# A change to a kernel

A Trainium2 kernel in raw Bass. Each change is traced through the code before it is run; then its result is given, and at the end why.

## The inputs

From the reference program:

~~~python
kernel_name = 'mk_seq_postln_d1_jaxref_r4_a786d5'
_drawn_inputs = setup_inputs
def setup_inputs(seed: int=0):
    np.random.seed(seed)
    _w = jnp.asarray
    def _L0_attn_setup():
        import jax, jax.numpy as jnp
        import numpy as np
        B, N, E, H = (2, 512, 256, 16)
        D = E // H
        LN_EPS = 1e-05
        key = jax.random.key(seed)
        k1, k2 = jax.random.split(key)
        x = jax.random.normal(k1, (B, N, E), dtype=jnp.float32)
        gamma = jnp.ones((E,), dtype=jnp.float32)
        beta = jnp.zeros((E,), dtype=jnp.float32)
        w_qkv = jax.random.normal(k2, (3 * E, E), dtype=jnp.float32) * E ** (-0.5)
        return {'x': x, 'gamma': gamma, 'beta': beta, 'w_qkv': w_qkv}
    _L0_attn_in = _L0_attn_setup()
    def _L0_ffn_setup():
        import jax, jax.numpy as jnp
        import numpy as np
        D_IN, D_HID = (256, 1024)
        def _ternary(key, shape):
            return jax.random.randint(key, shape, -1, 2).astype(jnp.float32)
        def _tlin(x, w, s):
            return jnp.einsum('bsi,oi->bso', x, w) * s
        key = jax.random.key(seed)
        ks = jax.random.split(key, 12)
        inv = lambda fan: 1.0 / np.sqrt(fan).astype(np.float32)
        return {'x': jax.random.normal(ks[0], (4, 512, D_IN), dtype=jnp.float32), 'w1_w': _ternary(ks[1], (D_HID, D_IN)), 'w1_s': jax.random.uniform(ks[2], (D_HID,), dtype=jnp.float32) * inv(D_IN), 'w2_w': _ternary(ks[3], (D_HID, D_IN)), 'w2_s': jax.random.uniform(ks[4], (D_HID,), dtype=jnp.float32) * inv(D_IN), 'h1_w': _ternary(ks[5], (D_HID, D_HID)), 'h1_s': jax.random.uniform(ks[6], (D_HID,), dtype=jnp.float32) * inv(D_HID), 'h2_w': _ternary(ks[7], (D_HID, D_HID)), 'h2_s': jax.random.uniform(ks[8], (D_HID,), dtype=jnp.float32) * inv(D_HID), 'w3_w': _ternary(ks[9], (D_IN, D_HID)), 'w3_s': jax.random.uniform(ks[10], (D_IN,), dtype=jnp.float32) * inv(D_HID)}
    _L0_ffn_in = _L0_ffn_setup()
    _d = {'L0_attn_x': _L0_attn_in['x'], 'L0_attn_gamma': _L0_attn_in['gamma'], 'L0_attn_beta': _L0_attn_in['beta'], 'L0_attn_w_qkv': _L0_attn_in['w_qkv'], 'L0_ffn_w1_w': _L0_ffn_in['w1_w'], 'L0_ffn_w1_s': _L0_ffn_in['w1_s'], 'L0_ffn_w2_w': _L0_ffn_in['w2_w'], 'L0_ffn_w2_s': _L0_ffn_in['w2_s'], 'L0_ffn_h1_w': _L0_ffn_in['h1_w'], 'L0_ffn_h1_s': _L0_ffn_in['h1_s'], 'L0_ffn_h2_w': _L0_ffn_in['h2_w'], 'L0_ffn_h2_s': _L0_ffn_in['h2_s'], 'L0_ffn_w3_w': _L0_ffn_in['w3_w'], 'L0_ffn_w3_s': _L0_ffn_in['w3_s']}
    _x0 = _d['L0_attn_x']
    _d['L0_attn_x'] = jax.random.normal(jax.random.fold_in(jax.random.key(seed), 1), (1, 4096, 256), dtype=_x0.dtype)
    del _x0
    return _d
def setup_inputs(seed=0):
    import zlib
    import numpy as np
    out = dict(_drawn_inputs(seed))
    spreads = {'L0_attn_gamma': (1.0, 0.2), 'L0_attn_beta': (0.0, 0.1)}
    factors = {'L0_ffn_w1_w': 8.0,
     'L0_ffn_w1_s': 8.0,
     'L0_ffn_w2_w': 8.0,
     'L0_ffn_w2_s': 8.0,
     'L0_ffn_h1_w': 8.0,
     'L0_ffn_h1_s': 8.0,
     'L0_ffn_h2_w': 8.0,
     'L0_ffn_h2_s': 8.0,
     'L0_ffn_w3_w': 8.0,
     'L0_ffn_w3_s': 8.0}
    for name, (base, spread) in spreads.items():
        noise = np.random.default_rng([zlib.crc32(name.encode()), seed]).standard_normal(out[name].shape)
        drawn = base * np.exp(spread * noise) if base else spread * noise
        out[name] = jnp.asarray(drawn.astype(out[name].dtype))
    for name, factor in factors.items():
        out[name] = (out[name] * factor).astype(out[name].dtype)
    return out
~~~

## The kernel

This version passes the check below. Parts that the changes do not touch are left out, as marked.

~~~python
import concourse.bass as bass
from concourse import mybir
from contextlib import ExitStack
fp32 = mybir.dt.float32
fp32r = mybir.dt.float32r
bf16 = mybir.dt.bfloat16
ALU = mybir.AluOpType
ACT = mybir.ActivationFunctionType
AX = mybir.AxisListType
S, E, H, FF = 4096, 256, 16, 1024
D = E // H
P = 128
EC, FC = E // P, FF // P
QB = 512
NJ = S // QB
TI = QB // P
G, GH = 4, 4
GE = GH * D
EPS = 1e-5
MASK = -1e30
VW = 32
ROWS = 4 * D
MROW = P - 2
NST, NMX, NPB = 3, 3, 2
AV_AFTER = 3
NQ = 4
def tiles_of(j):
    return TI * (j + 1)
TBASE = [sum(tiles_of(i) for i in range(j)) for j in range(NJ + 1)]
NT = TBASE[NJ]
def max_unit(j, n):
# ... lines 32 to 34 left out
NEXT = NJ
def units_of(J):
    return GH * TI * (J % NJ + 1)
class Plan:
    def __init__(self, steps, preps, maxima, lead):
# ... lines 40 to 43 left out
        self.units, at = {}, 0
        for j in steps:
            T = tiles_of(j)
# ... lines 47 to 64 left out
        if steps:
            self.misc.append(("acc", NJ - 1))
    def prep_count(self, J):
        return 1 + list(self.preps).index(J)
    def max_count(self, J):
        return 1 + self.maxima.index(J)
    def stages(self, j, t):
        return self.prep_at.get((j, t)), self.units[j, t]
LEAD = [0, 8, 12, 16, 20, 24, 0, 0]
NEXT_MAX_AT = 14
WITHIN = {J: (J - 2, 1) for J in range(2, NJ)}
START = Plan([], {NEXT: None, NEXT + 1: None}, [NEXT], LEAD)
GROUP = Plan(range(NJ), {**WITHIN, NEXT: (NJ - 1, 6), NEXT + 1: (NJ - 1, 10)}, list(range(1, NEXT + 1)), LEAD)
LAST = Plan(range(NJ), WITHIN, list(range(1, NJ)), LEAD)
def block_kernel(nc, x, gamma, beta, wqkv, w1, s1, w2, s2, h1w, h1s, h2w, h2s, w3, s3, out):
    with ExitStack() as ctx:
        def sb(name, shape, dt=fp32):
            return ctx.enter_context(nc.sbuf_tensor(name, shape, dt))
        xres = sb("xres", [P, S // P, E])
        ident = sb("ident", [P, P])
        eps = sb("eps", [P, 1])
        banks = [ctx.enter_context(nc.psum_tensor(f"bank{i}", [P, 512], fp32)) for i in range(8)]
        with ExitStack() as own:
            def sba(name, shape, dt=fp32):
                return own.enter_context(nc.sbuf_tensor(name, shape, dt))
            xnT = sba("xnT", [P, EC, S])
            KS = sba("KS", [P, GH, S], fp32r)
            QS = sba("QS", [P, NQ, GH, QB], fp32r)
            V = sba("V", [P, S // P, GH, VW])
            qscale = sba("qscale", [P, 1])
            mask = sba("mask", [P, P], bf16)
            ident16 = sba("ident16", [P, P], bf16)
            normalise(nc, x, gamma, beta, xres, ident, eps, xnT, KS, QS, V, qscale, mask, ident16, banks)
            attend(nc, wqkv, xres, ident, xnT, KS, QS, V, qscale, mask, ident16, banks)
        feed_forward(nc, w1, s1, w2, s2, h1w, h1s, h2w, h2s, w3, s3, out, xres, ident, eps, banks)
def clear(nc, sems):
    for s in sems:
        nc.gpsimd.sem_clear(s)
    nc.all_engine_barrier()
def normalise(nc, x, gamma, beta, xres, ident, eps, xnT, KS, QS, V, qscale, mask, ident16, banks):
    with ExitStack() as ctx:
        def sem(name):
            return ctx.enter_context(nc.semaphore(name))
        def sb(name, shape, dt=fp32):
            return ctx.enter_context(nc.sbuf_tensor(name, shape, dt))
        xn = sb("xn", [P, 2, TI, E])
        gb = sb("gb", [P, 2, EC])
        stats = sb("stats", [P, TI, 6])
        mv = sb("mv", [P, TI, 2])
        std = sb("std", [P, TI, 1])
        rstd = sb("rstd", [P, TI, 1])
# ... lines 116 to 126 left out
        block = ctx.enter_context(nc.Block())
        @block.sync
        def _(sp):
            sp.dma_start(gb[:, 0, :], gamma).then_inc(const_load, 16)
            sp.dma_start(gb[:, 1, :], beta).then_inc(const_load, 16)
            for c in range(NJ):
                sp.dma_start(xres[:, TI * c:TI * (c + 1), :],
                             x[0, QB * c:QB * (c + 1), :].rearrange("(t p) e -> p t e", p=P)).then_inc(x_load[c], 16)
        @block.gpsimd
        def _(pool):
            pool.memset(ident[:, :], 0.0).then_inc(zeroed, 1)
            pool.memset(mask[:, :], 0.0).then_inc(zeroed, 1)
            pool.memset(eps[:, :], EPS).then_inc(consts, 1)
            pool.memset(qscale[:, :], float(D) ** -0.5).then_inc(zeroed, 1)
            pool.wait_ge(zeroed, 3)
            pool.affine_select(out=ident[:, :], in_=ident[:, :], compare_op=ALU.not_equal, fill=1.0, base=0,
                               pattern=[[-1, P]], channel_multiplier=1).then_inc(consts, 1)
            pool.affine_select(out=mask[:, :], in_=mask[:, :], compare_op=ALU.is_ge, fill=MASK, base=0,
                               pattern=[[-1, P]], channel_multiplier=1).then_inc(consts, 1)
            pool.affine_select(out=qscale[:, :], in_=qscale[:, :], compare_op=ALU.is_gt, fill=1.0, base=GE,
                               pattern=[[0, 1]], channel_multiplier=-1).then_inc(consts, 1)
            pool.memset(V[:, :, :, :], 0.0).then_inc(zeroed, 1)
            pool.wait_ge(zeroed, 4)
            pool.memset(V[:, :, :, D:D + 1], 1.0).then_inc(consts, 1)
            pool.wait_ge(consts, 5)
            pool.memset(KS[ROWS:P, :, :].bitcast(fp32), 0.0).then_inc(zeroed, 1)
            pool.wait_ge(zeroed, 5)
            pool.memset(QS[ROWS:P, :, :, :].bitcast(fp32), 0.0).then_inc(zeroed, 1)
            pool.wait_ge(zeroed, 6)
            low = KS[P - 32:P, :, :]
            pool.affine_select(out=low, in_=low.bitcast(fp32), compare_op=ALU.is_gt, fill=1.0, base=MROW - (P - 32),
                               pattern=[[0, GH], [0, S]], channel_multiplier=-1).then_inc(consts, 1)
        @block.scalar
        def _(act):
            act.wait_ge(const_load, 32)
            def deviation(c):
                act.wait_ge(stat_done, 2 * TI * (c + 1))
                act.activation(std[:, :, :], mv[:, :, 1:2], ACT.Sqrt, bias=eps[:, :]).then_inc(std_done, 1)
            act.wait_ge(consts, 1)
            deviation(0)
            for c in range(NJ):
                if c < NJ - 1:
                    deviation(c + 1)
                for f in range(EC):
                    act.wait_ge(xnt_ready, EC * c + f + 1)
                    act.activation(xnT[:, f, QB * c:QB * (c + 1)], banks[(EC * c + f) % 4][:, :], ACT.Identity,
                                   scale=gb[:, 0, f:f + 1], bias=gb[:, 1, f:f + 1]).then_inc(xnt_done, 1)
        @block.vector
        def _(dve):
            for c in range(NJ):
                base = 2 * TI * c
                dve.wait_ge(x_load[c], 16)
                for i in range(TI):
                    dve.bn_stats(stats[:, i, :], xres[:, TI * c + i, :]).then_inc(stat_done, 1)
                dve.wait_ge(stat_done, base + TI)
                for i in range(TI):
                    dve.bn_aggr(mv[:, i, :], stats[:, i, :]).then_inc(stat_done, 1)
                dve.wait_ge(std_done, c + 1)
                dve.reciprocal(rstd[:, :, :], std[:, :, :]).then_inc(rstd_done, 1)
                dve.wait_ge(rstd_done, c + 1)
                if c >= 2:
                    dve.wait_ge(xnt_ready, EC * (c - 1))
                for i in range(TI):
                    dve.tensor_scalar(xn[:, c % 2, i, :], xres[:, TI * c + i, :], mv[:, i, 0:1], rstd[:, i, :],
                                      ALU.subtract, ALU.mult).then_inc(xn_done, 1)
            dve.wait_ge(consts, 2)
            dve.tensor_copy(ident16[:, :], ident[:, :]).then_inc(cast_done, 1)
        @block.tensor
        def _(pe):
            pe.wait_ge(consts, 2)
            for c in range(NJ):
                pe.wait_ge(xn_done, TI * (c + 1))
                for f in range(EC):
                    n = EC * c + f
                    if n >= 4:
                        pe.wait_ge(xnt_done, n - 3)
                    for i in range(TI):
                        last = pe.transpose(banks[n % 4][:, P * i:P * (i + 1)],
                                            xn[:, c % 2, i, P * f:P * (f + 1)], ident[:, :])
                    last.then_inc(xnt_ready, 1)
def attend(nc, wqkv, xres, ident, xnT, KS, QS, V, qscale, mask, ident16, banks):
    with ExitStack() as ctx:
        sems = []
        def sem(name):
            sems.append(ctx.enter_context(nc.semaphore(name)))
            return sems[-1]
        def sb(name, shape, dt=fp32):
            return ctx.enter_context(nc.sbuf_tensor(name, shape, dt))
        PR = sb("PR", [P, NPB, GH, QB])
        wg = sb("wg", [P, EC, 3 * GE])
        qk_hi = sb("qk_hi", [P, QB], fp32r)
        qk_lo = sb("qk_lo", [P, QB], fp32r)
        acc_sb = sb("acc_sb", [P, QB])
        pm = sb("pm", [P, GH * TI, NJ])
        rowmax = sb("rowmax", [P, GH * TI])
        mneg = sb("mneg", [P, 2, GH * TI], fp32r)
        mrow = sb("mrow", [2 * GH * TI, P], fp32r)
        recip = sb("recip", [P, TI, GH, 1])
        attn = sb("attn", [P, TI, GH, D])
        ST, MX, ACC, MISC = banks[0:NST], banks[NST:NST + NMX], banks[6], banks[7]
        wg_load = sem("wg_load")
        qk_ready = sem("qk_ready")
        hi_done = sem("hi_done")
        lo_done = sem("lo_done")
        stacked = sem("stacked")
        v_ready = sem("v_ready")
        v_done = sem("v_done")
        mx_ready = sem("mx_ready")
        mx_done = sem("mx_done")
        rowmax_done = sem("rowmax_done")
        mneg_hi = sem("mneg_hi")
        mneg_done = sem("mneg_done")
        mt_ready = sem("mt_ready")
        mrow_done = sem("mrow_done")
        max_stacked = sem("max_stacked")
        st_ready = sem("st_ready")
        exp_done = sem("exp_done")
        masked = sem("masked")
        av_done = sem("av_done")
        acc_done = sem("acc_done")
        at_ready = sem("at_ready")
        recip_done = sem("recip_done")
        attn_done = sem("attn_done")
        res_done = sem("res_done")
        def st_count(j, t, h):
            return GH * (TBASE[j] + t) + h + 1
        def st_bank(j, t, h):
            return ST[(st_count(j, t, h) - 1) % NST]
        def tile_count(j, t):
            return TBASE[j] + t + 1
        def program(g, plan):
            block = ctx_g.enter_context(nc.Block())
            @block.sync
            def _(sp):
                def load_weights():
                    if NJ - 1 in plan.preps:
                        sp.wait_ge(v_ready, plan.prep_count(NJ - 1))
                    sp.dma_start(wg[:, :, :], wqkv[bass.ds(g + 1, 1), :, :].rearrange("o p (c f) -> p (o c) f", c=EC))\
                      .then_inc(wg_load, 16)
                def stack(j, part, rows_q, rows_k):
                    for r in rows_q:
                        for h in range(GH):
                            sp.dma_start(QS[r * D:(r + 1) * D, j % NQ, h, :].bitcast(fp32),
                                         part[h * D:(h + 1) * D, :].bitcast(fp32)).then_inc(stacked, 16)
                    for r in rows_k:
                        for h in range(GH):
                            sp.dma_start(KS[r * D:(r + 1) * D, h, QB * j:QB * (j + 1)].bitcast(fp32),
                                         part[GE + h * D:GE + (h + 1) * D, :].bitcast(fp32)).then_inc(stacked, 16)
                def stack_block(J):
                    sp.wait_ge(hi_done, plan.prep_count(J))
                    stack(J % NJ, qk_hi, (0, 2), (0, 1))
                    sp.wait_ge(lo_done, plan.prep_count(J))
                    stack(J % NJ, qk_lo, (1, 3), (2, 3))
                def stack_max(J):
                    j = J % NJ
                    sp.wait_ge(mrow_done, plan.max_count(J))
                    for part in range(2):
                        sp.dma_start(QS[MROW + part:MROW + part + 1, j % NQ, :, :].bitcast(fp32),
                                     mrow[part * GH * TI:(part + 1) * GH * TI, :].bitcast(fp32)).then_inc(max_stacked, 16)
                if not plan.steps:
                    load_weights()
                    for J in plan.preps:
                        stack_block(J)
                    for J in plan.maxima:
                        stack_max(J)
                for j in plan.steps:
                    for t in range(tiles_of(j)):
                        if (j, t) == (NJ - 2, 0) and NEXT in plan.preps:
                            load_weights()
                        prepared, units = plan.stages(j, t)
                        if prepared:
                            stack_block(prepared)
                        for J, n in units:
                            if n == units_of(J) - 1:
                                stack_max(J)
                if NEXT in plan.preps:
                    sp.wait_ge(wg_load, 16)
                sp.wait_ge(stacked, 16 * 32 * len(plan.preps))
                sp.wait_ge(max_stacked, 32 * len(plan.maxima))
            @block.gpsimd
            def _(pool):
                for j in plan.steps:
                    for i in range(TI):
                        t = TI * j + i
                        pool.wait_ge(exp_done, st_count(j, t, GH - 1))
                        diag = PR[:, t % NPB, :, P * i:P * (i + 1)]
                        pool.affine_select(out=diag, in_=diag, compare_op=ALU.is_ge, fill=0.0, base=0,
                                           pattern=[[0, GH], [1, P]], channel_multiplier=-1).then_inc(masked, 1)
            @block.scalar
            def _(act):
                def prepare(J):
                    j, count = J % NJ, plan.prep_count(J)
                    act.wait_ge(qk_ready, count)
                    if count > 1:
                        act.wait_ge(stacked, 16 * 32 * (count - 1))
                    act.activation(qk_hi[:, :], MISC[:, :], ACT.Copy, scale=qscale[:, :]).then_inc(hi_done, 1)
                    act.wait_ge(v_ready, count)
                    act.activation(V[:, TI * j:TI * (j + 1), :, 0:D],
                                   MISC[:, 0:TI * GE].rearrange("p (i h d) -> p i h d", i=TI, h=GH),
                                   ACT.Copy).then_inc(v_done, 1)
                def copy_max(J):
                    count = plan.max_count(J)
                    act.wait_ge(mt_ready, count)
                    if count > 1:
                        act.wait_ge(max_stacked, 32 * (count - 1))
                    act.activation(mrow[:, :], MISC[0:2 * GH * TI, 0:P], ACT.Copy).then_inc(mrow_done, 1)
                def copy_acc(j):
                    act.wait_ge(av_done, tile_count(j, tiles_of(j) - 1))
                    if j >= 1:
                        act.wait_ge(at_ready, j)
                    act.activation(acc_sb[:, :], ACC[:, :], ACT.Copy).then_inc(acc_done, 1)
                if not plan.steps:
                    for J in plan.preps:
# ... lines 340 to 342 left out
                for j in plan.steps:
                    for t in range(tiles_of(j)):
                        prepared, units = plan.stages(j, t)
                        off = max(0, P * (t - TI * j))
                        for h in range(GH):
                            act.wait_ge(st_ready, st_count(j, t, h))
                            if h == 0 and tile_count(j, t) > NPB:
                                act.wait_ge(av_done, tile_count(j, t) - NPB)
# ... lines 351 to 359 left out
            def _(dve):
                def split(J):
                    count = plan.prep_count(J)
                    dve.wait_ge(hi_done, count)
                    if count > 1:
                        dve.wait_ge(stacked, 16 * 32 * (count - 1))
                    dve.scalar_tensor_tensor(out=qk_lo[:, :], in0=MISC[:, :], scalar=qscale[:, :],
                                             in1=qk_hi[:, :].bitcast(fp32), op0=ALU.mult, op1=ALU.subtract)\
                       .then_inc(lo_done, 1)
                def maximum(J, n):
                    h, i, c, width = max_unit(J % NJ, n)
                    v = plan.base[J] + n
                    dve.wait_ge(mx_ready, v + 1)
                    dve.reduce_max(pm[:, h * TI + i, c:c + 1], MX[v % NMX][:, 0:width], AX.X).then_inc(mx_done, 1)
                def row_maximum(J):
                    j, count = J % NJ, plan.max_count(J)
                    dve.wait_ge(mx_done, plan.base[J] + units_of(J))
                    dve.tensor_reduce(rowmax[:, :], pm[:, :, 0:j + 1], axis=AX.X, op=ALU.max).then_inc(rowmax_done, 1)
                    dve.wait_ge(rowmax_done, count)
                    if count > 1:
                        dve.wait_ge(mt_ready, count - 1)
                    dve.tensor_scalar(mneg[:, 0, :], rowmax[:, :], -1.0, None, ALU.mult).then_inc(mneg_hi, 1)
                    dve.wait_ge(mneg_hi, count)
                    dve.scalar_tensor_tensor(out=mneg[:, 1, :], in0=rowmax[:, :], scalar=-1.0,
                                             in1=mneg[:, 0, :].bitcast(fp32), op0=ALU.mult, op1=ALU.subtract)\
                       .then_inc(mneg_done, 1)
                def attention_out(j):
                    dve.wait_ge(at_ready, j + 1)
                    sums = MISC[:, :].rearrange("p (i h w) -> p i h w", i=TI, h=GH)
                    dve.reciprocal(recip[:, :, :, :], sums[:, :, :, D:D + 1]).then_inc(recip_done, 1)
                    dve.wait_ge(recip_done, j + 1)
                    dve.tensor_tensor(attn[:, :, :, :], sums[:, :, :, 0:D],
                                      recip[:, :, :, :].broadcast_to([P, TI, GH, D]), ALU.mult).then_inc(attn_done, 1)
                    dve.wait_ge(attn_done, j + 1)
                    own = xres[:, TI * j:TI * (j + 1), bass.ds(g * GE, GE)]
                    dve.tensor_tensor(own, own, attn[:, :, :, :].rearrange("p i h d -> p i (h d)"), ALU.add)\
                       .then_inc(res_done, 1)
                if not plan.steps:
                    for J in plan.preps:
                        split(J)
                    for J, n in plan.rest:
                        maximum(J, n)
                    for J in plan.maxima:
                        row_maximum(J)
                for j in plan.steps:
                    for t in range(tiles_of(j)):
                        prepared, units = plan.stages(j, t)
                        for J, n in units:
                            maximum(J, n)
                            if n == units_of(J) - 1:
                                row_maximum(J)
                        if t == 0 and j > 0:
                            attention_out(j - 1)
                        if prepared:
                            split(prepared)
                if plan.steps:
                    attention_out(NJ - 1)
            @block.tensor
            def _(pe):
                def misc_free(kind, j):
                    at = plan.misc.index((kind, j))
                    if at == 0:
                        return
                    kind, j = plan.misc[at - 1]
                    if kind == "qk":
                        pe.wait_ge(lo_done, plan.prep_count(j))
                    if kind == "v":
                        pe.wait_ge(v_done, plan.prep_count(j))
                    if kind == "max":
                        pe.wait_ge(mrow_done, plan.max_count(j))
                    if kind == "acc":
                        pe.wait_ge(attn_done, j + 1)
                def project(J):
# ... lines 433 to 436 left out
                    for c in range(EC):
                        last = pe.matmul(MISC[:, :], wg[:, c, 0:2 * GE], xnT[:, c, QB * j:QB * (j + 1)],
                                         start=(c == 0), stop=(c == EC - 1))
                    last.then_inc(qk_ready, 1)
                    misc_free("v", J)
                    for i in range(TI):
                        at = QB * j + P * i
                        for c in range(EC):
                            last = pe.matmul(MISC[:, GE * i:GE * (i + 1)], xnT[:, c, at:at + P],
                                             wg[:, c, 2 * GE:3 * GE], start=(c == 0), stop=(c == EC - 1))
                    last.then_inc(v_ready, 1)
                def maximum(J, n):
                    j = J % NJ
                    h, i, c, width = max_unit(j, n)
                    v = plan.base[J] + n
                    if n == 0 and J in plan.preps:
                        pe.wait_ge(stacked, 16 * 32 * plan.prep_count(J))
                    if v >= NMX:
                        pe.wait_ge(mx_done, v - NMX + 1)
# ... lines 456 to 458 left out
                    if diagonal:
                        last = pe.matmul(MX[v % NMX][:, width - P:width], ident16[:, :], mask[:, :],
                                         start=False, stop=True)
                    last.then_inc(mx_ready, 1)
                def transpose_max(J):
                    misc_free("max", J)
# ... lines 465 to 475 left out
                def product(j, t):
# ... lines 477 to 482 left out
                    if t >= TI * j:
                        pe.wait_ge(masked, t + 1)
                    pe.wait_ge(exp_done, st_count(j, t, GH - 1))
                    for h in range(GH):
                        last = pe.matmul(ACC[VW * h:VW * (h + 1), off:QB], V[:, t, h, :], PR[:, t % NPB, h, off:QB],
                                         start=(t == 0), stop=(t == tiles_of(j) - 1))
                    last.then_inc(av_done, 1)
                def transpose_acc(j):
                    misc_free("acc", j)
                    pe.wait_ge(acc_done, j + 1)
                    for i in range(TI):
                        last = pe.transpose(MISC[:, P * i:P * (i + 1)], acc_sb[:, P * i:P * (i + 1)], ident[:, :])
                    last.then_inc(at_ready, 1)
                if not plan.steps:
                    for J in plan.preps:
# ... lines 498 to 518 left out
                    product(j, tiles_of(j) - 1)
                if plan.steps:
                    transpose_acc(NJ - 1)
        with ExitStack() as ctx_g:
            program(-1, START)
        clear(nc, sems)
        with nc.Fori(0, G - 1) as g:
            with ExitStack() as ctx_g:
                program(g, GROUP)
            clear(nc, sems)
        with ExitStack() as ctx_g:
            program(G - 1, LAST)
def feed_forward(nc, w1, s1, w2, s2, h1w, h1s, h2w, h2s, w3, s3, out, xres, ident, eps, banks):
    with ExitStack() as ctx:
        sems = []
        def sem(name, kept=False):
            s = ctx.enter_context(nc.semaphore(name))
            if not kept:
                sems.append(s)
            return s
        def sb(name, shape, dt=fp32):
            return ctx.enter_context(nc.sbuf_tensor(name, shape, dt))
        w1_sb = sb("w1_sb", [P, EC, FF])
        w2_sb = sb("w2_sb", [P, EC, FF])
        h1_sb = sb("h1_sb", [P, FC, FF])
        h2_sb = sb("h2_sb", [P, FC, FF])
        w3_sb = sb("w3_sb", [P, FC, E])
        s_sb = sb("s_sb", [P, 4, FC])
        s3_sb = sb("s3_sb", [P, E])
        x1 = sb("x1", [P, 2, TI, E])
        x1T = sb("x1T", [P, 2, EC, QB])
        hid = sb("hid", [P, 3, FC, QB])
        gate = sb("gate", [P, 2, QB])
        stats = sb("ff_stats", [P, TI, 6])
        mv = sb("ff_mv", [P, TI, 2])
        std = sb("ff_std", [P, TI, 1])
        rstd = sb("ff_rstd", [P, TI, 1])
        ystats = sb("y_stats", [P, TI, 6])
        ymv = sb("y_mv", [P, TI, 2])
        ystd = sb("y_std_sb", [P, TI, 1])
        yrstd = sb("y_rstd_sb", [P, TI, 1])
        y = sb("y", [P, 2, TI, E])
        o_sb = sb("o_sb", [P, 2, TI, E])
        NR = 6
        RING, TB = banks[0:NR], banks[6:8]
        NS, NY = 2 * TI, 3 * TI
        w_load = [sem(f"w_load{i}", kept=True) for i in range(5)]
        s_load = sem("s_load", kept=True)
        x1_stat = sem("x1_stat")
        x1_std = sem("x1_std")
        x1_rstd = sem("x1_rstd")
        y_std = sem("y_std")
        y_rstd = sem("y_rstd")
        x1_done = sem("x1_done")
        x1t_ready = sem("x1t_ready")
        x1t_done = sem("x1t_done")
        glu_ready = sem("glu_ready")
        silu_done = sem("silu_done")
        glu_done = sem("glu_done")
        hid_ready = sem("hid_ready")
        gelu_done = sem("gelu_done")
        y_ready = sem("y_ready")
        y_done = sem("y_done")
        y_stat = sem("y_stat")
        o_done = sem("o_done")
        stored = sem("stored")
# ... lines 585 to 587 left out
            def _(sp):
                for T in range(2):
                    sp.wait_ge(o_done, T + 1)
                    sp.dma_start(out_v[bass.ds(2 * b + T, 1), :, :, :].rearrange("o p t e -> p (o t) e"),
                                 o_sb[:, T, :, :]).then_inc(stored, 16)
                sp.wait_ge(stored, 32)
            @block.scalar
            def _(act):
                def copy_x1T(T):
                    for f in range(EC):
                        act.wait_ge(x1t_ready, EC * T + f + 1)
                        act.activation(x1T[:, T, f, :], TB[f][:, :], ACT.Copy).then_inc(x1t_done, 1)
                def std_x1(T):
                    act.wait_ge(x1_stat, NS * (T + 1))
                    act.activation(std[:, :, :], mv[:, :, 1:2], ACT.Sqrt, bias=eps[:, :]).then_inc(x1_std, 1)
                def std_y(T):
                    act.wait_ge(y_stat, NY * (T + 1))
                    act.activation(ystd[:, :, :], ymv[:, :, 1:2], ACT.Sqrt, bias=eps[:, :]).then_inc(y_std, 1)
# ... lines 606 to 685 left out
                def transpose_x1(T):
                    pe.wait_ge(x1_done, TI * (T + 1))
                    for f in range(EC):
                        for i in range(TI):
                            last = pe.transpose(TB[f][:, P * i:P * (i + 1)], x1[:, T, i, P * f:P * (f + 1)],
                                                ident[:, :])
                        last.then_inc(x1t_ready, 1)
# ... lines 693 to 731 left out
            def _(sp):
                for v, s in enumerate((s1, s2, h1s, h2s)):
                    sp.dma_start(s_sb[:, v, :], s).then_inc(s_load, 16)
                sp.dma_start(s3_sb[:, :], s3.rearrange("(o e) -> o e", o=1).broadcast_to([P, E])).then_inc(s_load, 16)
                for n, (dst, src) in enumerate(((w1_sb, w1), (w2_sb, w2), (h1_sb, h1w), (h2_sb, h2w), (w3_sb, w3))):
                    sp.dma_start(dst[:, :, :], src.rearrange("(c p) f -> p c f", p=P)).then_inc(w_load[n], 16)
                sp.wait_ge(s_load, 16 * 5)
                for n in range(5):
                    sp.wait_ge(w_load[n], 16)
        out_v = out.rearrange("o (b t p) e -> b p (o t) e", p=P, t=TI)
# ... lines 742 to 745 left out
_OUTS = [((1, S, E), "float32")]
def kernel(**inputs):
# ... lines 748 to 752 left out
    wqkv = _np.ascontiguousarray(w.transpose(1, 4, 3, 0, 2).reshape(G, P, EC * 3 * GE))
    def by_chunk(v):
        return _np.asarray(v).reshape(-1, P).T
# ... lines 756 to 766 left out
    for name, a in laid.items():
        a = _np.ascontiguousarray(a)
        arrays[f"in_{name}_dram"] = a
        args.append(nc.dram_tensor(f"in_{name}_dram", a.shape, _mybir.dt.from_np(a.dtype), kind="ExternalInput").ap())
    for i, (shape, dtype) in enumerate(_OUTS):
        args.append(nc.dram_tensor(f"out_{i}_dram", shape, _mybir.dt.from_np(_np.dtype(dtype)), kind="ExternalOutput").ap())
# ... lines 773 to 776 left out
~~~

## The check

Each version is built for the chip and then run in the instruction-level simulator with its race detector on. The run must end, and the outputs must be finite and agree with the reference within bounds. A version can fail by a data race, a semaphore race, a deadlock, NaN or inf, wrong values, a read of memory that it has not written, or a refusal by the build. The simulator fills memory that was never written with NaN and refuses most reads of bytes that still belong to an earlier tile.

## Change 1, to the kernel above

~~~diff
--- before.py
+++ after.py
@@ -4,6 +4,7 @@
 fp32 = mybir.dt.float32
 fp32r = mybir.dt.float32r
 bf16 = mybir.dt.bfloat16
+int32 = mybir.dt.int32
 ALU = mybir.AluOpType
 ACT = mybir.ActivationFunctionType
 AX = mybir.AxisListType
@@ -16,6 +17,8 @@
 TI = QB // P
 G, GH = 4, 4
 GE = GH * D
+LOW_BITS = 12
+WC = 2048
 EPS = 1e-5
 MASK = -1e30
 VW = 32
@@ -83,6 +86,7 @@
         xres = sb("xres", [P, S // P, E])
         ident = sb("ident", [P, P])
         eps = sb("eps", [P, 1])
+        low_bits = sb("low_bits", [1, 1], int32)
         banks = [ctx.enter_context(nc.psum_tensor(f"bank{i}", [P, 512], fp32)) for i in range(8)]
         with ExitStack() as own:
             def sba(name, shape, dt=fp32):
@@ -95,8 +99,15 @@
             mask = sba("mask", [P, P], bf16)
             ident16 = sba("ident16", [P, P], bf16)
             normalise(nc, x, gamma, beta, xres, ident, eps, xnT, KS, QS, V, qscale, mask, ident16, banks)
-            attend(nc, wqkv, xres, ident, xnT, KS, QS, V, qscale, mask, ident16, banks)
-        feed_forward(nc, w1, s1, w2, s2, h1w, h1s, h2w, h2s, w3, s3, out, xres, ident, eps, banks)
+            attend(nc, wqkv, xres, ident, xnT, KS, QS, V, qscale, mask, ident16, banks,
+                   (w1, w2, h1w, h2w, w3), low_bits)
+        inexact = nc.values_load(low_bits[0:1, 0:1], min_val=0, max_val=2 ** LOW_BITS - 1)
+        with nc.If(inexact == 0):
+            nc.all_engine_barrier()
+            feed_forward_exact(nc, w1, s1, w2, s2, h1w, h1s, h2w, h2s, w3, s3, out, xres, ident, eps, banks)
+        with nc.Else():
+            nc.all_engine_barrier()
+            feed_forward(nc, w1, s1, w2, s2, h1w, h1s, h2w, h2s, w3, s3, out, xres, ident, eps, banks)
 def clear(nc, sems):
     for s in sems:
         nc.gpsimd.sem_clear(s)
@@ -204,7 +215,7 @@
                         last = pe.transpose(banks[n % 4][:, P * i:P * (i + 1)],
                                             xn[:, c % 2, i, P * f:P * (f + 1)], ident[:, :])
                     last.then_inc(xnt_ready, 1)
-def attend(nc, wqkv, xres, ident, xnT, KS, QS, V, qscale, mask, ident16, banks):
+def attend(nc, wqkv, xres, ident, xnT, KS, QS, V, qscale, mask, ident16, banks, ff_weights, low_bits):
     with ExitStack() as ctx:
         sems = []
         def sem(name):
@@ -223,6 +234,11 @@
         mrow = sb("mrow", [2 * GH * TI, P], fp32r)
         recip = sb("recip", [P, TI, GH, 1])
         attn = sb("attn", [P, TI, GH, D])
+        low_row = sb("low_row", [1, P])
+        low_part = sb("low_part", [P, 1])
+        low_max = sb("low_max", [P, 1], int32)
+        chunks = [xnT[:, 0, WC * slot:WC * (slot + 1)].bitcast(int32) for slot in range(2)]
+        ored = xnT[:, 1, 0:WC].bitcast(int32)
         ST, MX, ACC, MISC = banks[0:NST], banks[NST:NST + NMX], banks[6], banks[7]
         wg_load = sem("wg_load")
         qk_ready = sem("qk_ready")
@@ -248,12 +264,22 @@
         recip_done = sem("recip_done")
         attn_done = sem("attn_done")
         res_done = sem("res_done")
+        first_chunk = sem("first_chunk")
+        chunk_load = [sem(f"chunk_load{i}") for i in range(2)]
+        or_done = sem("or_done")
+        row_load = sem("row_load")
         def st_count(j, t, h):
             return GH * (TBASE[j] + t) + h + 1
         def st_bank(j, t, h):
             return ST[(st_count(j, t, h) - 1) % NST]
         def tile_count(j, t):
             return TBASE[j] + t + 1
+        def weight_chunks():
+            for w in ff_weights:
+                r = WC // w.shape[1]
+                for at in range(0, w.shape[0], P * r):
+                    yield w[at:at + P * r, :].rearrange("(p r) f -> p (r f)", r=r).bitcast(int32)
+        n_chunks = len(list(weight_chunks()))
         def program(g, plan):
             block = ctx_g.enter_context(nc.Block())
             @block.sync
@@ -299,6 +325,17 @@
                         for J, n in units:
                             if n == units_of(J) - 1:
                                 stack_max(J)
+                if plan is LAST:
+                    sp.wait_ge(v_ready, plan.prep_count(NJ - 1))
+                    for n, chunk in enumerate(weight_chunks()):
+                        if n == 0:
+                            sp.dma_start(ored, chunk).then_inc(first_chunk, 16)
+                            continue
+                        if n >= 3:
+                            sp.wait_ge(or_done, n - 2)
+                        sp.dma_start(chunks[n % 2], chunk).then_inc(chunk_load[n % 2], 16)
+                    sp.wait_ge(or_done, n_chunks + 2)
+                    sp.dma_start(low_row[:, :], low_part[:, :]).then_inc(row_load, 16)
                 if NEXT in plan.preps:
                     sp.wait_ge(wg_load, 16)
                 sp.wait_ge(stacked, 16 * 32 * len(plan.preps))
@@ -394,6 +431,22 @@
                     own = xres[:, TI * j:TI * (j + 1), bass.ds(g * GE, GE)]
                     dve.tensor_tensor(own, own, attn[:, :, :, :].rearrange("p i h d -> p i (h d)"), ALU.add)\
                        .then_inc(res_done, 1)
+                def test_weights():
+                    dve.wait_ge(first_chunk, 16)
+                    for n in range(1, n_chunks):
+                        dve.wait_ge(chunk_load[n % 2], 16 * ((n + 1) // 2))
+                        if n >= 2:
+                            dve.wait_ge(or_done, n - 1)
+                        dve.tensor_tensor(ored, ored, chunks[n % 2], ALU.bitwise_or).then_inc(or_done, 1)
+                    dve.wait_ge(or_done, n_chunks - 1)
+                    dve.tensor_scalar(ored, ored, 2 ** LOW_BITS - 1, None, ALU.bitwise_and).then_inc(or_done, 1)
+                    dve.wait_ge(or_done, n_chunks)
+                    dve.tensor_reduce(low_max[:, :], ored, axis=AX.X, op=ALU.max).then_inc(or_done, 1)
+                    dve.wait_ge(or_done, n_chunks + 1)
+                    dve.tensor_copy(low_part[:, :], low_max[:, :]).then_inc(or_done, 1)
+                    dve.wait_ge(row_load, 16)
+                    dve.tensor_reduce(low_bits[:, :], low_row[:, :], axis=AX.X, op=ALU.max).then_inc(or_done, 1)
+                    dve.wait_ge(or_done, n_chunks + 3)
                 if not plan.steps:
                     for J in plan.preps:
                         split(J)
@@ -412,6 +465,8 @@
                             attention_out(j - 1)
                         if prepared:
                             split(prepared)
+                if plan is LAST:
+                    test_weights()
                 if plan.steps:
                     attention_out(NJ - 1)
             @block.tensor
@@ -528,6 +583,283 @@
             clear(nc, sems)
         with ExitStack() as ctx_g:
             program(G - 1, LAST)
+def feed_forward_exact(nc, w1, s1, w2, s2, h1w, h1s, h2w, h2s, w3, s3, out, xres, ident, eps, banks):
+    with ExitStack() as ctx:
+        sems = []
+        def sem(name, kept=False):
+            s = ctx.enter_context(nc.semaphore("e_" + name))
+            if not kept:
+                sems.append(s)
+            return s
+        def sb(name, shape, dt=fp32):
+            return ctx.enter_context(nc.sbuf_tensor("e_" + name, shape, dt))
+        NB = 4
+        NR, NTMP = 6, 4
+        RING, TB = banks[0:NR], banks[6:8]
+        UNITS = 3 * FC
+        NS = 2 * TI
+        NY = 3 * TI
+        w1_sb = sb("w1_sb", [P, EC, FF], fp32r)
+        w2_sb = sb("w2_sb", [P, EC, FF], fp32r)
+        h1_sb = sb("h1_sb", [P, FC, FF], fp32r)
+        h2_sb = sb("h2_sb", [P, FC, FF], fp32r)
+        w3_sb = sb("w3_sb", [P, FC, E], fp32r)
+        s_sb = sb("s_sb", [P, 4, FC])
+        s3_sb = sb("s3_sb", [P, E])
+        x1T = sb("x1T", [P, 2, EC, QB], fp32r)
+        hid = sb("hid", [P, 2, 2, FC, QB], fp32r)
+        tmp = sb("tmp", [P, NTMP, QB])
+        y = sb("y", [P, TI, E])
+        stats = sb("stats", [P, TI, 6])
+        mv = sb("mv", [P, TI, 2])
+        std = sb("std", [P, TI, 1])
+        rstd = sb("rstd", [P, TI, 1])
+        ystats = sb("y_stats", [P, TI, 6])
+        ymv = sb("y_mv", [P, TI, 2])
+        ystd = sb("y_std_sb", [P, TI, 1])
+        yrstd = sb("y_rstd_sb", [P, TI, 1])
+        w_load = [sem(f"w_load{i}", kept=True) for i in range(5)]
+        s_load = sem("s_load", kept=True)
+        x1_stat = sem("x1_stat")
+        x1_std = sem("x1_std")
+        x1_rstd = sem("x1_rstd")
+        x1_done = sem("x1_done")
+        x1_kept = sem("x1_kept")
+        x1t_ready = sem("x1t_ready")
+        x1t_hi = sem("x1t_hi")
+        x1t_lo = sem("x1t_lo")
+        glu_ready = sem("glu_ready")
+        silu_done = sem("silu_done")
+        glu_done = sem("glu_done")
+        hid_ready = sem("hid_ready")
+        gelu_done = sem("gelu_done")
+        hi_done = sem("hi_done")
+        parts_done = sem("parts_done")
+        y_ready = sem("y_ready")
+        y_done = sem("y_done")
+        y_stat = sem("y_stat")
+        y_std = sem("y_std")
+        y_rstd = sem("y_rstd")
+        o_done = sem("o_done")
+        stored = sem("stored")
+        def unit(T, n):
+            return UNITS * T + n
+        def program(b):
+            block = ctx_b.enter_context(nc.Block())
+            @block.sync
+            def _(sp):
+                for T in range(NB):
+                    sp.wait_ge(o_done, T + 1)
+                    sp.dma_start(out_v[bass.ds(NB * b + T, 1), :, :, :].rearrange("o p t e -> p (o t) e"),
+                                 y[:, :, :]).then_inc(stored, 16)
+                sp.wait_ge(stored, 16 * NB)
+            @block.gpsimd
+            def _(pool):
+                pool.wait_ge(stored, 16 * NB)
+            @block.scalar
+            def _(act):
+                def std_x1(T):
+                    act.wait_ge(x1_stat, NS * (T + 1))
+                    act.activation(std[:, :, :], mv[:, :, 1:2], ACT.Sqrt, bias=eps[:, :]).then_inc(x1_std, 1)
+                def std_y(T):
+                    act.wait_ge(y_stat, NY * (T + 1))
+                    act.activation(ystd[:, :, :], ymv[:, :, 1:2], ACT.Sqrt, bias=eps[:, :]).then_inc(y_std, 1)
+                def copy_x1T(T):
+                    for f in range(EC):
+                        act.wait_ge(x1t_ready, EC * T + f + 1)
+                        act.activation(x1T[:, 0, f, :], TB[f][:, :], ACT.Copy).then_inc(x1t_hi, 1)
+                def gated_hi(T, o):
+                    act.wait_ge(glu_done, FC * T + o + 1)
+                    act.activation(hid[:, T % 2, 0, o, :], tmp[:, unit(T, o) % NTMP, :], ACT.Copy).then_inc(hi_done, 1)
+                def tmp_free(u):
+                    if u >= NTMP:
+                        act.wait_ge(parts_done, u - NTMP + 1)
+                std_x1(0)
+                copy_x1T(0)
+                for T in range(NB):
+                    for o in range(FC):
+                        act.wait_ge(glu_ready, FC * T + o + 1)
+                        tmp_free(unit(T, o))
+                        act.activation(tmp[:, unit(T, o) % NTMP, :], RING[2 * (o % 3)][:, :], ACT.Silu,
+                                       scale=s_sb[:, 0, o:o + 1]).then_inc(silu_done, 1)
+                        if o > 0:
+                            gated_hi(T, o - 1)
+                    gated_hi(T, FC - 1)
+                    for n in range(2 * FC):
+                        u = unit(T, FC + n)
+                        act.wait_ge(hid_ready, 2 * FC * T + n + 1)
+                        tmp_free(u)
+                        act.activation(tmp[:, u % NTMP, :], RING[(4 + n) % NR][:, :], ACT.Gelu,
+                                       scale=s_sb[:, 2 + n // FC, n % FC:n % FC + 1]).then_inc(gelu_done, 1)
+                        if n == 4:
+                            if T > 0:
+                                std_y(T - 1)
+                            if T < NB - 1:
+                                std_x1(T + 1)
+                    if T < NB - 1:
+                        copy_x1T(T + 1)
+                std_y(NB - 1)
+            @block.vector
+            def _(dve):
+                def tokens(T):
+                    return [xres[:, bass.ds(TI * NB * b + TI * T + i, 1), :].rearrange("p o e -> p (o e)")
+                            for i in range(TI)]
+                def x1_statistics(T):
+                    for i in range(TI):
+                        dve.bn_stats(stats[:, i, :], tokens(T)[i]).then_inc(x1_stat, 1)
+                    dve.wait_ge(x1_stat, NS * T + TI)
+                    for i in range(TI):
+                        dve.bn_aggr(mv[:, i, :], stats[:, i, :]).then_inc(x1_stat, 1)
+                def x1_normalise(T):
+                    dve.wait_ge(x1_std, T + 1)
+                    if T >= 2:
+                        dve.wait_ge(stored, 16 * (T - 1))
+                    dve.reciprocal(rstd[:, :, :], std[:, :, :]).then_inc(x1_rstd, 1)
+                    dve.wait_ge(x1_rstd, T + 1)
+                    for i in range(TI):
+                        dve.tensor_scalar(y[:, i, :], tokens(T)[i], mv[:, i, 0:1], rstd[:, i, :],
+                                          ALU.subtract, ALU.mult).then_inc(x1_done, 1)
+                    for i in range(TI):
+                        own = tokens(T)[i]
+                        dve.tensor_scalar(own, own, mv[:, i, 0:1], rstd[:, i, :],
+                                          ALU.subtract, ALU.mult).then_inc(x1_kept, 1)
+                def x1T_low(T):
+                    for f in range(EC):
+                        dve.wait_ge(x1t_hi, EC * T + f + 1)
+                        dve.tensor_tensor(x1T[:, 1, f, :], TB[f][:, :], x1T[:, 0, f, :].bitcast(fp32), ALU.subtract)\
+                           .then_inc(x1t_lo, 1)
+                def low_part(u, buffer, c):
+                    dve.wait_ge(hi_done, u + 1)
+                    dve.tensor_tensor(hid[:, buffer, 1, c, :], tmp[:, u % NTMP, :],
+                                      hid[:, buffer, 0, c, :].bitcast(fp32), ALU.subtract).then_inc(parts_done, 1)
+                def y_read(T):
+                    if T > 0:
+                        dve.wait_ge(stored, 16 * T)
+                    dve.wait_ge(y_ready, T + 1)
+                    for i in range(TI):
+                        dve.tensor_tensor(y[:, i, :], RING[2 + i][:, 0:E], s3_sb[:, :], ALU.mult).then_inc(y_done, 1)
+                def y_statistics(T):
+                    for i in range(TI):
+                        dve.wait_ge(y_done, TI * T + i + 1)
+                        dve.wait_ge(x1_kept, TI * T + i + 1)
+                        dve.tensor_tensor(y[:, i, :], y[:, i, :], tokens(T)[i], ALU.add).then_inc(y_stat, 1)
+                    for i in range(TI):
+                        dve.wait_ge(y_stat, NY * T + i + 1)
+                        dve.bn_stats(ystats[:, i, :], y[:, i, :]).then_inc(y_stat, 1)
+                    dve.wait_ge(y_stat, NY * T + 2 * TI)
+                    for i in range(TI):
+                        dve.bn_aggr(ymv[:, i, :], ystats[:, i, :]).then_inc(y_stat, 1)
+                def y_normalise(T):
+                    dve.wait_ge(y_std, T + 1)
+                    dve.reciprocal(yrstd[:, :, :], ystd[:, :, :]).then_inc(y_rstd, 1)
+                    dve.wait_ge(y_rstd, T + 1)
+                    for i in range(TI):
+                        last = dve.tensor_scalar(y[:, i, :], y[:, i, :], ymv[:, i, 0:1], yrstd[:, i, :],
+                                                 ALU.subtract, ALU.mult)
+                    last.then_inc(o_done, 1)
+                x1_statistics(0)
+                x1_normalise(0)
+                x1T_low(0)
+                for T in range(NB):
+                    if T > 0:
+                        y_read(T - 1)
+                    for o in range(FC):
+                        u = unit(T, o)
+                        dve.wait_ge(silu_done, FC * T + o + 1)
+                        dve.scalar_tensor_tensor(out=tmp[:, u % NTMP, :], in0=RING[2 * (o % 3) + 1][:, :],
+                                                 scalar=s_sb[:, 1, o:o + 1], in1=tmp[:, u % NTMP, :],
+                                                 op0=ALU.mult, op1=ALU.mult).then_inc(glu_done, 1)
+                        if o > 0:
+                            low_part(u - 1, T % 2, o - 1)
+                    low_part(unit(T, FC - 1), T % 2, FC - 1)
+                    if T > 0:
+                        y_statistics(T - 1)
+                    for n in range(2 * FC):
+                        u = unit(T, FC + n)
+                        buffer = (T + 1 + n // FC) % 2
+                        dve.wait_ge(gelu_done, 2 * FC * T + n + 1)
+                        dve.tensor_copy(hid[:, buffer, 0, n % FC, :], tmp[:, u % NTMP, :]).then_inc(hi_done, 1)
+                        low_part(u, buffer, n % FC)
+                        if n == 2 and T < NB - 1:
+                            x1_statistics(T + 1)
+                        if n == 5 and T > 0:
+                            y_normalise(T - 1)
+                        if n == 9 and T < NB - 1:
+                            x1_normalise(T + 1)
+                    if T < NB - 1:
+                        x1T_low(T + 1)
+                y_read(NB - 1)
+                y_statistics(NB - 1)
+                y_normalise(NB - 1)
+            @block.tensor
+            def _(pe):
+                def transpose_x1(T):
+                    pe.wait_ge(x1_done, TI * (T + 1))
+                    for f in range(EC):
+                        for i in range(TI):
+                            last = pe.transpose(TB[f][:, P * i:P * (i + 1)], y[:, i, P * f:P * (f + 1)], ident[:, :])
+                        last.then_inc(x1t_ready, 1)
+                transpose_x1(0)
+                for T in range(NB):
+                    for o in range(FC):
+                        if T > 0 and o in (1, 2):
+                            pe.wait_ge(y_done, TI * (T - 1) + 2 * o)
+                        if o >= 3:
+                            pe.wait_ge(glu_done, FC * T + o - 2)
+                        for w, at in ((w1_sb, 0), (w2_sb, 1)):
+                            for c in range(EC):
+                                if o == 0 and at == 0:
+                                    pe.wait_ge(x1t_lo, EC * T + c + 1)
+                                for part in range(2):
+                                    last = pe.matmul(RING[2 * (o % 3) + at][:, :], w[:, c, P * o:P * (o + 1)],
+                                                     x1T[:, part, c, :], start=(c == 0 and part == 0),
+                                                     stop=(c == EC - 1 and part == 1))
+                        last.then_inc(glu_ready, 1)
+                    for n in range(2 * FC):
+                        layer, o = divmod(n, FC)
+                        w = (h1_sb, h2_sb)[layer]
+                        if n == 0:
+                            pe.wait_ge(glu_done, FC * T + NR)
+                        if n >= NR:
+                            pe.wait_ge(gelu_done, 2 * FC * T + n - NR + 1)
+                        for c in range(FC):
+                            if o == 0:
+                                pe.wait_ge(parts_done, unit(T, FC * layer) + c + 1)
+                            for part in range(2):
+                                last = pe.matmul(RING[(4 + n) % NR][:, :], w[:, c, P * o:P * (o + 1)],
+                                                 hid[:, (T + layer) % 2, part, c, :], start=(c == 0 and part == 0),
+                                                 stop=(c == FC - 1 and part == 1))
+                        last.then_inc(hid_ready, 1)
+                    if T < NB - 1:
+                        transpose_x1(T + 1)
+                    pe.wait_ge(gelu_done, 2 * FC * T + FC + TI + 2)
+                    for c in range(FC):
+                        pe.wait_ge(parts_done, unit(T, 2 * FC) + c + 1)
+                        for i in range(TI):
+                            for part in range(2):
+                                last = pe.matmul(RING[2 + i][:, 0:E], hid[:, T % 2, part, c, P * i:P * (i + 1)],
+                                                 w3_sb[:, c, :], start=(c == 0 and part == 0),
+                                                 stop=(c == FC - 1 and part == 1))
+                    last.then_inc(y_ready, 1)
+        with ExitStack() as ctx_l:
+            block = ctx_l.enter_context(nc.Block())
+            @block.sync
+            def _(sp):
+                for v, s in enumerate((s1, s2, h1s, h2s)):
+                    sp.dma_start(s_sb[:, v, :], s).then_inc(s_load, 16)
+                sp.dma_start(s3_sb[:, :], s3.rearrange("(o e) -> o e", o=1).broadcast_to([P, E])).then_inc(s_load, 16)
+                sp.wait_ge(s_load, 16 * 5)
+            @block.gpsimd
+            def _(pool):
+                for n, (dst, src) in enumerate(((w1_sb, w1), (w2_sb, w2), (h1_sb, h1w), (h2_sb, h2w), (w3_sb, w3))):
+                    pool.dma_start(dst[:, :, :], src.rearrange("(c p) f -> p c f", p=P)).then_inc(w_load[n], 16)
+                for n in range(5):
+                    pool.wait_ge(w_load[n], 16)
+        out_v = out.rearrange("o (b t p) e -> b p (o t) e", p=P, t=TI)
+        with nc.Fori(0, NJ // NB) as b:
+            with ExitStack() as ctx_b:
+                program(b)
+            clear(nc, sems)
 def feed_forward(nc, w1, s1, w2, s2, h1w, h1s, h2w, h2s, w3, s3, out, xres, ident, eps, banks):
     with ExitStack() as ctx:
         sems = []
~~~

### Trace

1. Hunks, in order.
- An `int32` name, `LOW_BITS = 12`, `WC = 2048`, and a `[1, 1]` int32 tensor `low_bits`.
- `attend` gains the five weights and `low_bits`. After it, `values_load`, `nc.If` and `nc.Else` choose between `feed_forward_exact` and `feed_forward`.
- `attend` gains `low_row`, `low_part`, `low_max`, views of `xnT` (`chunks`, `ored`), five semaphores and `weight_chunks`.
- Under `plan is LAST`, sync loads the weight chunks and DVE runs `test_weights`.
- `feed_forward_exact` is new: fp32r weights, `x1T`, `hid`, `tmp`, one `y`, RING banks 0-5 and TB banks 6-7.

2. Chunk count. `w1` and `w2` are [256,1024], so r=2 and there is one chunk each. `h1w` and `h2w` give four each. `w3` is [1024,256], so r=8 and one chunk. `n_chunks` is 11.
Increments of `or_done`: ten ORs, the AND makes 11, the reduce 12, the copy 13, the last reduce 14. Sync waits `n_chunks + 2` = 13 before the row DMA, and DVE's last wait is 14. These agree.

3. Are chunk slots reused safely? n=1 uses slot 1 and n=2 slot 0, both unguarded and distinct. n=3 waits `or_done` 1, the OR that read slot 1. n=10 waits 8, the OR of chunk 8 in slot 0. DVE's thresholds `16*((n+1)//2)` are 16,16,32,32 and finally 80 for n=10, which is slot 0's fifth load. A slot has only one load in flight, so no threshold can be met by mixed completions.

4. Is `xnT` still being read when chunks land? Its readers are the projections. Sync waits `v_ready` at the count of block 7, the last key of `WITHIN`, and PE completes matmuls in order. `ored` lies in half 1 and `chunks` in half 0, columns 0-4095, so they are disjoint.

5. Can DVE stall the block in `test_weights`? Every maximum and split is already ahead of it on DVE. Sync reaches the chunk loads after its stacking, which needs of DVE only work that is ahead of `test_weights`. PE's last `transpose_acc` needs `attn_done` of block 6 at most, made at step (7,0). No cycle.

6. Operand legality of the test. OR and AND run on int32 in SBUF; the Trainium skill's page on DVE scalar operands says bit-vector mode passes raw bits exactly. After the AND, values are at most 4095, exact in the fp32 max and copies. The row DMA goes from `[128,1]` to `[1,128]`, 128 elements either way, with partitions on dim 0. The drawn weights are ternary times 8, so low bits are zero and the exact branch runs.

7. The branch. `low_bits` has its last write waited at 14 before the block ends, and it lives outside `own`. Both arms open with a barrier. The code of `nc.Else` and `values_load` is not printed; their behaviour is not guessed.

8. Space in the exact arm, bytes per partition. Outer: 32768+512+4+4 = 33288. Weights: 8192+8192+32768+32768+8192 = 90112, giving 123400. Scales 128+1024: 124552. `x1T` 8192: 132744. `hid` 65536: 198280. `tmp` 8192: 206472. `y` 4096: 210568. Statistics 320: 210888. The usable space is about 208 KiB, about 212,800, so about 1,900 remain, enough for small alignment.
In `attend`: outer and own 181260, PR 197644, wg 199180, three 2048s 205324, small tensors to 207628, plus 520 = 208148. It fits.

9. Weight loads. fp32 DRAM goes to fp32r tiles by `pool.dma_start`; a cast must be on GpSimd, and it is. All five are waited in that block before the loop. With the low 12 bits zero the weights lose nothing, and activations are carried as hi plus lo.

10. `hi_done` is incremented by ACT (units 0-7 of a tile) and DVE (8-23). Can increments mix? DVE's first own increment follows `low_part` of unit 7, which waited 8, all ACT's. ACT's next increment, unit 24, waits `glu_done` 9, issued by DVE after `low_part(23)` waited 24. The two engines' runs are strictly ordered.

11. `tmp` slots. Silu or gelu of unit u waits `parts_done` u-3, so unit u-4 was read by `low_part`, which itself waited the hi copy. At u=4: 1; at u=95: 92. DVE at glu o=3 runs `low_part(2)`, while ACT at o=4 needs only unit 0. No stall.

12. PSUM ring. Glu o uses banks 2(o%3) and the next; o=3 waits `glu_done` 1, o=7 waits 5. Hidden n=0 uses bank 4 after `glu_done` 6 (o=5 done); its c loop then waits eight `parts_done`, releasing banks 0-3 for n=2..5. n=15 uses bank 1 and waits gelu count 10, thus n=9.
The product writes banks 2-5, last used by n=10..13, and waits count 14. Next tile's o=0 writes banks 0,1, last n=14,15; the product's final wait is `parts_done` for unit 23, after both gelus. At T=1, o=1 waits `y_done` 2 for banks 2,3 and o=2 waits 4 for banks 4,5. Closed.

13. `hid` buffers. T=0: glu writes buffer 0, layer 0 reads 0 and DVE writes 1, layer 1 reads 1 and writes 0. Unit 16 overwrites buffer 0 only after `hid_ready` 9, which follows all layer-0 matmuls. T=1 glu writes buffer 1 after `glu_ready` 9, behind layer 1 of T=0. T=1 layer 0 rewrites buffer 0 behind the product.

14. The single `y` holds x1, then the sum, then output. x1(1) is written at T=0, n=9; the earlier reader is `transpose_x1(0)`, finished because `x1T_low(0)` waited `x1t_hi`. At T=1, `y_read(0)` comes after `x1T_low(1)`. `y_normalise(0)` at n=5 raises `o_done` 1; `x1_normalise(2)` at n=9 waits `stored` 16. `x1_normalise(3)` waits 32; `y_read(3)` waits 48. The DMA's only producer signal is on the last of four DVE writes; VectorE's queue is strict FIFO, as the PSUM page states, and the pipe drains between ops.

15. In-place x1 in `xres`: the second set of `tensor_scalar` reads and writes the same tokens, and `y_statistics` waits `x1_kept`. Same-engine reads after writes of `mv`, `rstd`, `ystats` and `ymv` each have a wait: `mv` is covered since `x1_std` follows `x1_stat` NS(T+1); `ymv` likewise by `y_std`.

16. Progress across engines at T=1. DVE does `y_read(0)`, glu, `y_statistics(0)`, then n=2 statistics of tile 2. ACT at n=4 waits `y_stat` 12 and `x1_stat` 24, which DVE raises without needing any gelu after n=2. DVE n=5 and n=9 wait those results. PE's transposes follow n=9. No cycle. TB rewriting is behind `x1_done`, which follows `x1T_low` on DVE. DVE operands never pair two PSUM inputs.

17. Loop reset. The block waits `stored` 64; `w_load` and `s_load` are left out of `clear` and not waited again. Second trip b=1 uses tiles 16-31 of `xres`.

18. Nothing found fails. The riskiest access is the reuse of `y` under the output DMA, closed by `dve.wait_ge(stored, 16 * (T - 1))`. Residual doubt is the unseen If/Else builder and the tight spare space of about 1,900 bytes. The forecast is a pass.

Verdict before the run: it passes the check (chance of passing: 79 in 100).

### Result

The version passed the check.

## Why change 1 passed

A near version was refused by the build:

~~~text
AssertionError: a register-held lhsT / LDWEIGHTS address is not supported with float32 operands
  line 854, in feed_forward_exact: program(b)
  line 786, in program: @block.tensor
  line 796, in _: transpose_x1(0)
  line 793, in transpose_x1: last = pe.transpose(TB[f][:, P * i:P * (i + 1)], tok.rearrange("p o e -> p (o e)"),
~~~

From that version to this one (the hunks that bear on the fault; 7 others are left out):

~~~diff
--- before.py
+++ after.py
@@ -710,10 +713,15 @@
                 def x1_normalise(T):
                     dve.wait_ge(x1_std, T + 1)
+                    if T >= 2:
+                        dve.wait_ge(stored, 16 * (T - 1))
                     dve.reciprocal(rstd[:, :, :], std[:, :, :]).then_inc(x1_rstd, 1)
                     dve.wait_ge(x1_rstd, T + 1)
                     for i in range(TI):
+                        dve.tensor_scalar(y[:, i, :], tokens(T)[i], mv[:, i, 0:1], rstd[:, i, :],
+                                          ALU.subtract, ALU.mult).then_inc(x1_done, 1)
+                    for i in range(TI):
                         own = tokens(T)[i]
                         dve.tensor_scalar(own, own, mv[:, i, 0:1], rstd[:, i, :],
-                                          ALU.subtract, ALU.mult).then_inc(x1_done, 1)
+                                          ALU.subtract, ALU.mult).then_inc(x1_kept, 1)
                 def x1T_low(T):
                     for f in range(EC):
@@ -790,7 +798,5 @@
                     for f in range(EC):
                         for i in range(TI):
-                            tok = xres[:, bass.ds(TI * NB * b + TI * T + i, 1), P * f:P * (f + 1)]
-                            last = pe.transpose(TB[f][:, P * i:P * (i + 1)], tok.rearrange("p o e -> p (o e)"),
-                                                ident[:, :])
+                            last = pe.transpose(TB[f][:, P * i:P * (i + 1)], y[:, i, P * f:P * (f + 1)], ident[:, :])
                         last.then_inc(x1t_ready, 1)
                 transpose_x1(0)
~~~

The near version broke at the input of `transpose_x1`. The exact arm's block body runs in `nc.Fori(0, NJ // NB)`, so `tokens(T)` addresses `xres` through `bass.ds(TI * NB * b + ...)`, an offset held in a register. `pe.transpose` takes its data as the stationary operand: the near version passed `tok`, cut from `xres` that way in fp32, and the build stopped with "a register-held lhsT / LDWEIGHTS address is not supported with float32 operands". That rule comes from the message.

This version transposes `y[:, i, P * f:P * (f + 1)]`, whose address is fixed. `x1_normalise` first writes the normalised tokens into `y`, and a second pass keeps x1 in `xres` for the residual. The dynamic slices now appear on DVE and, for the output in DRAM, in the DMA.

The price is that `y` has three uses. `dve.wait_ge(stored, 16 * (T - 1))` holds x1 of tile T until the output of tile T-2 has been stored, `x1_done` orders the transposes after the copy, and `x1_kept` orders the residual add after the in-place pass. The near version stopped in the build, so its other differences were not run.

On a chip. No chip run of this version is shown, and a pass in the simulator leaves that open.

The trace in hindsight. The forecast was right. Step 14 traced what the repair brings with it: `y` under its three uses, with waits 16 and 32 for x1 of tiles 2 and 3 and 48 for the last `y_read`.

No step asked whether the stationary operand's address is fixed, the rule that refused the near version. Step 14's "the pipe drains between ops" is weak support, since the VectorE page says DRAIN is not a data-visibility fence. Step 5 leans on the left-out `plan.misc` order; step 7 left `values_load` and `nc.Else` open. The pass settles that both arms build and that about 1,900 spare bytes suffice. The inputs' zero low bits select the exact arm, so the other arm was not run.

To carry over. When tensor work moves inside a runtime loop, check whether any fp32 operand that `pe.transpose` or a matmul takes as stationary is sliced by the loop register. If it is copied to a fixed buffer instead, trace every other use of that buffer.
